# A change to a kernel

A Trainium2 kernel in Tile for eight cores. Each change is traced through the code before it is run; then its result is given, and at the end why.

## The inputs

From the reference program:

~~~python
kernel_name = 'mk_seq_preln_d1_jaxref_r4_4589a2'
~~~

The reference program's inputs, by name, type and shape, before any split over the cores:

~~~text
L0_attn_hidden_states: bfloat16 [4, 512, 512]
L0_attn_Wq: bfloat16 [512, 1024]
L0_attn_Wk: bfloat16 [512, 1024]
L0_attn_Wv: bfloat16 [512, 2048]
L0_attn_Wg: bfloat16 [512, 2048]
L0_attn_Ws: bfloat16 [512, 1024]
L0_attn_Wo: bfloat16 [2048, 512]
L0_attn_g_norm_weight: bfloat16 [128]
L0_ffn_gate_w: bfloat16 [512, 1536]
L0_ffn_up_w: bfloat16 [512, 1536]
L0_ffn_down_w: bfloat16 [1536, 512]
L0_ffn_gate_scale: bfloat16 [1536]
L0_ffn_up_scale: bfloat16 [1536]
L0_ffn_down_scale: bfloat16 [512]
~~~

## The kernel

This version passes the check below. Lines that stand in the diff are not repeated here, as marked.

~~~python
import concourse.bass as bass
import concourse.tile as tile
from concourse import mybir
from concourse.libnrt import logical_to_physical_core_id, get_dma_mask_from_physical
from concourse.masks import make_identity
F32 = mybir.dt.float32
BF16 = mybir.dt.bfloat16
I16 = mybir.dt.int16
ACTF = mybir.ActivationFunctionType
ALU = mybir.AluOpType
AX = mybir.AxisListType
ALL8 = ("core_a", "core_b", "hbm")
P = 128
T = 512
D = 512
NC = 4
NP = 4
EPS = 1e-5
def input_shard_spec():
    return {
        "L0_attn_hidden_states": (("core_a", "core_b"), None, None),
        "L0_attn_Wq": (None, "hbm"),
        "L0_attn_Wk": (None, "hbm"),
        "L0_attn_Wv": (None, "hbm"),
        "L0_attn_Wg": (None, "hbm"),
        "L0_attn_Ws": (None, "hbm"),
        "L0_attn_Wo": ("hbm", None),
        "L0_ffn_gate_w": ("hbm", ("core_a", "core_b")),
        "L0_ffn_up_w": ("hbm", ("core_a", "core_b")),
        "L0_ffn_down_w": (None, ALL8),
        "L0_ffn_gate_scale": (("core_a", "core_b"),),
        "L0_ffn_up_scale": (("core_a", "core_b"),),
        "L0_ffn_down_scale": (ALL8,),
    }
def chip_peer(arm, rank):
    logical = arm.logical - arm.logical % 8 + rank
    node = int(arm) // 128 * 128
    phys = None
    for k in range(8):
        cand = type(arm)(int(arm) - int(arm) % 8 + k, n=arm_n(arm))
        if cand.logical == logical:
            phys = cand
    assert phys is not None and phys.pa.rid == arm.pa.rid
    mask = get_dma_mask_from_physical((int(arm) - node), (int(phys) - node))
    return phys.pa.pnc, phys.pa.rid, mask
def arm_n(arm):
    return 128
def kernel(tc: tile.TileContext, ins: dict, outs: list) -> None:
    nc = tc.nc
    out = outs[0]
# ... lines 51 to 60 stand in the diff
        wg = cp.tile([P, 4, 1024], BF16, name="wg")
        wq = cp.tile([P, 4, 512], BF16, name="wq")
        wkk = cp.tile([P, 4, 512], BF16, name="wkk")
        ws = cp.tile([P, 4, 512], BF16, name="ws")
# ... lines 65 to 84 stand in the diff
                          in_=ins["L0_ffn_up_w"][:].rearrange("(k p) n -> p k n", p=P))
        nc.sync.dma_start(out=fw[:, 1536:2304].rearrange("p (t d) -> p t d", t=12),
                          in_=ins["L0_ffn_down_w"][:].rearrange("(t p) d -> p t d", p=P))
        nc.sync.dma_start(out=fs[:, 0:384], in_=ins["L0_ffn_gate_scale"][:].unsqueeze(0).to_broadcast([P, 384]))
        nc.sync.dma_start(out=fs[:, 384:768], in_=ins["L0_ffn_up_scale"][:].unsqueeze(0).to_broadcast([P, 384]))
# ... lines 90 to 107 stand in the diff
            st = wk.tile([P, 6], F32, name="ln_st")
            mv = wk.tile([P, 2], F32, name="ln_mv")
            rs = wk.tile([P, 1], F32, name="ln_rs")
            nc.vector.bn_stats(out=st[:], in_=src)
            nc.vector.bn_aggr(out=mv[:], in_=st[:])
            nc.gpsimd.tensor_scalar(out=rs[:], in0=mv[:, 1:2], scalar1=EPS, scalar2=None, op0=ALU.add)
            nc.gpsimd.tensor_tensor(out=rs[:], in0=rs[:], in1=mhalf[:, 0:1], op=ALU.pow)
            nc.vector.tensor_scalar(out=dst, in0=src, scalar1=mv[:, 0:1], scalar2=rs[:],
                                    op0=ALU.subtract, op1=ALU.mult)
        xnT = cp.tile([P, 4, T], BF16, name="xnT")
        for c in range(NC):
            xn = wk.tile([P, D], BF16, name="xn")
            layernorm(xb[:, c, :], xn[:])
# ... lines 121 to 208 stand in the diff
                nc.tensor.matmul(pz_[:], lhsT=ones[:], rhs=eacc[:], start=False, stop=True)
            rz = wk.tile([P, 512], F32, name="rz")
            nc.scalar.activation(out=rz[:], in_=pz_[:], func=ACTF.Ln)
            nc.scalar.activation(out=rz[:], in_=rz[:], func=ACTF.Exp, scale=-1.0)
            if c == 0:
# ... lines 214 to 235 stand in the diff
            nc.vector.tensor_tensor(out=ok3, in0=ok3, in1=mx[:].unsqueeze(2).to_broadcast([P, 8, 64]),
                                    op=ALU.subtract)
            ee = wk.tile([P, 512], F32, name="ee")
# ... lines 239 to 321 stand in the diff
                for arm in tc.SwitchCoreId([mybir.EngineType.Pool], n=128):
                    rank = arm.logical % 8
                    pnc, rid, m = chip_peer(arm, rank ^ 1)
                    cc.remote_dma(recv[g][:], part[:, 2 * g + 1 - rank % 2, :], remote_sem=cc.sems[0],
                                  pid=pnc, routing_id=rid, dma_engine_mask=m)
                    n_eng = bin(m).count("1")
                cc.wait_inc(cc.sems[0], n_eng, acquire=[recv[g][:]])
        def ffn(g):
            x1 = wk.tile([P, 512], F32, name="x1")
            nc.vector.tensor_tensor(out=x1[:], in0=part[:, bass.ds(pid % 2 + 2 * g, 1), :].rearrange("p o f -> p (o f)"),
                                    in1=recv[g][:], op=ALU.add)
            xn2 = wk.tile([P, 512], BF16, name="xn2")
            layernorm(x1[:], xn2[:])
            pt = psum("pt2", BF16)
            for k in range(4):
                nc.tensor.transpose(pt[:, k * P:(k + 1) * P], xn2[:, k * P:(k + 1) * P], ident[:])
# ... lines 338 to 358 stand in the diff
                                 start=ct == 0, stop=ct == 11)
            nc.vector.tensor_tensor(out=osend[g][:], in0=py[:], in1=x1[:], op=ALU.add)
        def gather(g):
            with tc.collective(replica_groups=groups, shared_outs=[gath[g][:]], sems=1, alternate_barrier_sems=True) as cc:
                for arm in tc.SwitchCoreId([mybir.EngineType.Pool], n=128):
                    rank = arm.logical % 8
                    pnc, rid, m = chip_peer(arm, 0)
                    cc.remote_dma(gath[g][:, rank, :], osend[g][:], remote_sem=cc.sems[0],
                                  pid=pnc, routing_id=rid, dma_engine_mask=m)
                    if rank == 0:
                        tot = 0
                        for r in range(8):
                            src = [a for a in range(int(arm) - int(arm) % 8, int(arm) - int(arm) % 8 + 8)
                                   if type(arm)(a, n=128).logical % 8 == r][0]
                            tot += bin(chip_peer(type(arm)(src, n=128), 0)[2]).count("1")
                        cc.wait_inc(cc.sems[0], tot, acquire=[gath[g][:]])
# ... lines 375 to 384 stand in the diff
~~~

## The check

Each version is built for the chip and then run in the instruction-level simulator with its race detector on. The run must end, and the outputs must be finite and agree with the reference within bounds. A version can fail by a data race, a semaphore race, a deadlock, NaN or inf, wrong values, a read of memory that it has not written, or a refusal by the build. The simulator fills memory that was never written with NaN and refuses most reads of bytes that still belong to an earlier tile. Tile gives a tile its slot at its first write; tiles of one tag take their slots in the order in which the code first writes them, while other ready work may be reordered; a deadlock over slots is found when the kernel is built.

## Change 1, to the kernel above

~~~diff
--- before.py
+++ after.py
@@ -51,10 +51,11 @@
     x_d = ins["L0_attn_hidden_states"]
     groups = [list(range(8))]
     pid = nc.vector.partition_id()
+    PE = mybir.EngineType.PE
     with (
         tc.sbuf_pool(name="const", bufs=1) as cp,
         tc.sbuf_pool(name="wk", bufs=2) as wk,
-        tc.psum_pool(name="ps", bufs=5) as ps,
+        tc.psum_pool(name="ps", bufs=6) as ps,
         tc.psum_pool(name="pst", bufs=1) as pst,
     ):
         xb = cp.tile([P, NC, D], BF16, name="xb")
@@ -65,20 +66,20 @@
         wv = cp.tile([P, 4, 1024], BF16, name="wv")
         wo = cp.tile([P, 8, 512], BF16, name="wo")
         gn = cp.tile([P, 1], BF16, name="gn")
+        FW = 2304
+        fw = cp.tile([P, FW], BF16, name="fw")
+        fs = cp.tile([P, 832], BF16, name="fs")
         for c in range(NC):
             nc.sync.dma_start(out=xb[:, c, :], in_=x_d[0, c * P:(c + 1) * P, :])
         wg_v = ins["L0_attn_Wg"][:].rearrange("(k p) n -> p k n", p=P)
-        for k in range(4):
-            (nc.scalar if k % 2 else nc.sync).dma_start(out=wg[:, k, :], in_=wg_v[:, k, :])
+        for n in range(2):
+            nc.sync.dma_start(out=wg[:, :, n * 512:(n + 1) * 512], in_=wg_v[:, :, n * 512:(n + 1) * 512])
+        nc.sync.dma_start(out=ws[:], in_=ins["L0_attn_Ws"][:].rearrange("(k p) n -> p k n", p=P))
+        nc.sync.dma_start(out=wkk[:], in_=ins["L0_attn_Wk"][:].rearrange("(k p) n -> p k n", p=P))
         nc.sync.dma_start(out=wq[:], in_=ins["L0_attn_Wq"][:].rearrange("(k p) n -> p k n", p=P))
-        nc.sync.dma_start(out=wkk[:], in_=ins["L0_attn_Wk"][:].rearrange("(k p) n -> p k n", p=P))
-        nc.sync.dma_start(out=ws[:], in_=ins["L0_attn_Ws"][:].rearrange("(k p) n -> p k n", p=P))
         nc.sync.dma_start(out=wv[:], in_=ins["L0_attn_Wv"][:].rearrange("(k p) n -> p k n", p=P))
+        nc.sync.dma_start(out=gn[:], in_=ins["L0_attn_g_norm_weight"][:].rearrange("(p o) -> p o", o=1))
         nc.sync.dma_start(out=wo[:], in_=ins["L0_attn_Wo"][:].rearrange("(h p) n -> p h n", p=P))
-        nc.sync.dma_start(out=gn[:], in_=ins["L0_attn_g_norm_weight"][:].rearrange("(p o) -> p o", o=1))
-        FW = 2304
-        fw = cp.tile([P, FW], BF16, name="fw")
-        fs = cp.tile([P, 832], BF16, name="fs")
         nc.sync.dma_start(out=fw[:, 0:768].rearrange("p (k n) -> p k n", k=2),
                           in_=ins["L0_ffn_gate_w"][:].rearrange("(k p) n -> p k n", p=P))
         nc.sync.dma_start(out=fw[:, 768:1536].rearrange("p (k n) -> p k n", k=2),
@@ -90,18 +91,13 @@
         nc.sync.dma_start(out=fs[:, 768:832], in_=ins["L0_ffn_down_scale"][:].unsqueeze(0).to_broadcast([P, 64]))
         ident = cp.tile([P, P], BF16, name="ident")
         make_identity(nc, ident[:])
+        mhalf = cp.tile([P, 8], F32, name="mhalf")
+        nc.gpsimd.memset(mhalf[:], -0.5)
         ones = cp.tile([P, P], BF16, name="ones")
         nc.gpsimd.memset(ones[:], 1.0)
         mask = cp.tile([P, P], BF16, name="mask")
         nc.gpsimd.affine_select(out=mask[:], in_=ones[:], pattern=[[1, P]],
                                 compare_op=ALU.is_ge, fill=0.0, base=0, channel_multiplier=-1)
-        mhalf = cp.tile([P, 8], F32, name="mhalf")
-        nc.gpsimd.memset(mhalf[:], -0.5)
-        hbd = [cp.tile([P, NP, 128], BF16, name=f"hbd{c}") for c in range(3)]
-        h2bd = [cp.tile([P, NP, 256], BF16, name=f"h2bd{c}") for c in range(3)]
-        for c in range(3):
-            nc.gpsimd.memset(hbd[c][:], 0.0)
-            nc.gpsimd.memset(h2bd[c][:], 0.0)
         def psum(name, dt=F32):
             return ps.tile([P, 512 if dt == F32 else 1024], dt, name=name, tag="pp")
         def layernorm(src, dst):
@@ -121,88 +117,49 @@
             pt = psum("pt", BF16)
             for k in range(4):
                 nc.tensor.transpose(pt[:, k * P:(k + 1) * P], xn[:, k * P:(k + 1) * P], ident[:])
-            nc.vector.tensor_copy(out=xnT[:, :, c * P:(c + 1) * P],
-                                  in_=pt[:, 0:512].rearrange("p (k t) -> p k t", k=4))
-        nc.scalar.preload_act_table_set("silu_and_others")
-        sg = cp.tile([P, NC, 1024], BF16, name="sg")
-        for c in range(NC):
-            for n in range(2):
-                pg = psum("pg")
-                for k in range(4):
-                    nc.tensor.matmul(pg[:], lhsT=xnT[:, k, c * P:(c + 1) * P],
-                                     rhs=wg[:, k, n * 512:(n + 1) * 512], start=k == 0, stop=k == 3)
-                nc.scalar.activation(out=sg[:, c, n * 512:(n + 1) * 512], in_=pg[:], func=ACTF.Silu)
+            nc.scalar.activation(out=xnT[:, :, c * P:(c + 1) * P],
+                                 in_=pt[:, 0:512].rearrange("p (k t) -> p k t", k=4), func=ACTF.Copy)
+        tc.keep_in_program_order(nc.scalar.preload_act_table_set("silu_and_others"))
+        sgT = cp.tile([P, 8, T], BF16, name="sgT")
+        for h in range(8):
+            pg = psum("pg")
+            for k in range(4):
+                nc.tensor.matmul(pg[:], lhsT=wg[:, k, h * P:(h + 1) * P], rhs=xnT[:, k, :], start=k == 0, stop=k == 3)
+            nc.scalar.activation(out=sgT[:, h, :], in_=pg[:], func=ACTF.Silu)
+        pre = tc.keep_in_program_order(nc.scalar.preload_act_table_set("natural_log_exp_and_others"))
         qT = cp.tile([P, NP, T], BF16, name="qT")
         kT = cp.tile([P, NP, T], BF16, name="kT")
-        for w, dst, isq in ((wq, qT, True), (wkk, kT, False)):
-            for p in range(NP):
-                pq = psum("pq")
-                for k in range(4):
-                    nc.tensor.matmul(pq[:], lhsT=w[:, k, p * P:(p + 1) * P], rhs=xnT[:, k, :],
-                                     start=k == 0, stop=k == 3)
-                if isq:
-                    nc.scalar.activation(out=dst[:, p, :], in_=pq[:], func=ACTF.Copy, scale=0.125)
-                else:
-                    nc.vector.tensor_copy(out=dst[:, p, :], in_=pq[:])
-        ex = cp.tile([P, FW], BF16, name="ex")
-        nc.vector.tensor_scalar(out=ex[:].bitcast(I16), in0=fw[:].bitcast(I16), scalar1=0x7F80, scalar2=None,
-                                op0=ALU.bitwise_and)
-        nc.vector.tensor_scalar(out=ex[:], in0=ex[:], scalar1=2.0 ** -6, scalar2=24.0, op0=ALU.max, op1=ALU.mult)
-        nc.gpsimd.tensor_tensor(out=fw[:], in0=fw[:], in1=ex[:], op=ALU.add)
-        nc.gpsimd.tensor_tensor(out=fw[:], in0=fw[:], in1=ex[:], op=ALU.subtract)
-        fq = fw
-        for o, n, rep, so in ((0, 384, 2, 0), (768, 384, 2, 384), (1536, 64, 12, 768)):
-            nc.gpsimd.tensor_tensor(
-                out=fq[:, o:o + n * rep].rearrange("p (r n) -> p r n", r=rep),
-                in0=fw[:, o:o + n * rep].rearrange("p (r n) -> p r n", r=rep),
-                in1=fs[:, so:so + n].unsqueeze(1).to_broadcast([P, rep, n]), op=ALU.mult)
-        every = cp.tile([P, 8, FW], BF16, name="every")
-        with tc.collective(replica_groups=groups, shared_outs=[every[:]], sems=1, alternate_barrier_sems=True) as cc:
-            inc = cc.remote_dma_broadcast_einops(every[:], fq[:], remote_sem=cc.sems[0], repeat="R p f -> S p R f")
-            cc.wait_inc(cc.sems[0], inc, acquire=[every[:]])
-        gnf = cp.tile([P, 1], F32, name="gnf")
-        nc.vector.tensor_copy(out=gnf[:], in_=gn[:])
-        nc.vector.tensor_scalar(out=wo[:], in0=wo[:], scalar1=gnf[:], scalar2=None, op0=ALU.mult)
-        psH = pst.tile([P, NP, 128], F32, name="psH")
-        psH2 = [pst.tile([P, 2, 256], F32, name=f"psH2{i}") for i in range(2)]
-        nc.scalar.preload_act_table_set("natural_log_exp_and_others")
+        psH = pst.tile([P, 512], F32, name="psH")
+        psH2 = pst.tile([P, 512], F32, name="psH2")
         eacc = cp.tile([P, 512], BF16, name="eacc")
         part = cp.tile([P, NC, 512], BF16, name="part")
         recv = [cp.tile([P, 512], BF16, name=f"recv{g}") for g in range(2)]
         osend = [cp.tile([P, 512], BF16, name=f"osend{g}") for g in range(2)]
         gath = [cp.tile([P, 8, 512], BF16, name=f"gath{g}") for g in range(2)]
-        for g in range(2):
-            nc.gpsimd.memset(gath[g][:], 0.0)
+        every = cp.tile([P, 8, FW], BF16, name="every")
+        gnf = cp.tile([P, 1], F32, name="gnf")
+        nc.vector.tensor_copy(out=gnf[:], in_=gn[:])
+        st_prev = [None, None]
         def chunk(c):
             tk = slice(c * P, (c + 1) * P)
             pe = psum("pe")
             for k in range(4):
                 nc.tensor.matmul(pe[:], lhsT=xnT[:, k, tk], rhs=ws[:, k, :], start=k == 0, stop=k == 3)
             E = wk.tile([P, 512], BF16, name="E")
-            es = wk.tile([P, 512], F32, name="es")
+            es = wk.tile([P, 512], F32, name="es", bufs=1)
             nc.vector.tensor_scalar(out=es[:], in0=pe[:], scalar1=-32.0, scalar2=32.0, op0=ALU.max, op1=ALU.min)
             nc.scalar.activation(out=E[:], in_=es[:], func=ACTF.Exp)
-            V = wk.tile([P, 1024], BF16, name="V")
-            for n in range(2):
-                pv = psum("pv")
-                for k in range(4):
-                    nc.tensor.matmul(pv[:], lhsT=xnT[:, k, tk], rhs=wv[:, k, n * 512:(n + 1) * 512],
-                                     start=k == 0, stop=k == 3)
-                if n == 0:
-                    nc.vector.tensor_copy(out=V[:, 0:512], in_=pv[:])
+            for w, dst, isq in ((wkk, kT, False), (wq, qT, True)):
+                pq = psum("pq")
+                for p in range(NP):
+                    for k in range(4):
+                        nc.tensor.matmul(pq[:, p * P:(p + 1) * P], lhsT=w[:, k, p * P:(p + 1) * P], rhs=xnT[:, k, tk],
+                                         start=k == 0, stop=k == 3)
+                pv3 = pq[:].rearrange("p (a t) -> p a t", a=NP)
+                if isq:
+                    nc.scalar.activation(out=dst[:, :, tk], in_=pv3, func=ACTF.Copy, scale=0.125)
                 else:
-                    nc.scalar.activation(out=V[:, 512:1024], in_=pv[:], func=ACTF.Copy)
-            s1 = [psum("s1a"), psum("s1b")]
-            for p in range(NP):
-                for e in range(2):
-                    r = slice(e * 64, (e + 1) * 64)
-                    nc.tensor.matmul(s1[e][:, p * P:(p + 1) * P], lhsT=kT[r, p, tk], rhs=qT[r, p, tk],
-                                     start=True, stop=True)
-            A1 = [wk.tile([P, NP, P], BF16, name=f"A1{e}") for e in range(2)]
-            mb = mask[:].unsqueeze(1).to_broadcast([P, NP, P])
-            for e in range(2):
-                nc.vector.tensor_tensor(out=A1[e][:], in0=s1[e][:].rearrange("p (a t) -> p a t", a=NP),
-                                        in1=mb, op=ALU.mult)
+                    nc.vector.tensor_copy(out=dst[:, :, tk], in_=pv3)
             pz_ = psum("pz")
             nc.tensor.matmul(pz_[:], lhsT=mask[:], rhs=E[:], start=True, stop=c == 0)
             if c:
@@ -214,22 +171,37 @@
                 nc.gpsimd.tensor_copy(out=eacc[:], in_=E[:])
             elif c < 3:
                 nc.gpsimd.tensor_tensor(out=eacc[:], in0=eacc[:], in1=E[:], op=ALU.add)
-            pet = psum("pet", BF16)
-            for p in range(NP):
-                nc.tensor.transpose(pet[:, p * P:(p + 1) * P], E[:, p * P:(p + 1) * P], ident[:])
-            ET = wk.tile([P, NP, P], BF16, name="ET")
-            nc.vector.tensor_copy(out=ET[:], in_=pet[:, 0:512].rearrange("p (a t) -> p a t", a=NP))
-            pok = psum("pok")
-            for p in range(NP):
+            s1 = [psum("s1a"), psum("s1b")]
+            with tc.manual_schedule(engines={PE}):
+                for p in range(NP):
+                    for e in range(2):
+                        r = slice(e * 64, (e + 1) * 64)
+                        nc.tensor.matmul(s1[e][:, p * P:(p + 1) * P], lhsT=kT[r, p, tk], rhs=qT[r, p, tk],
+                                         start=True, stop=True)
+            A1 = [wk.tile([P, NP, P], BF16, name=f"A1{e}") for e in range(2)]
+            mb = mask[:].unsqueeze(1).to_broadcast([P, NP, P])
+            for e in range(2):
+                nc.vector.tensor_tensor(out=A1[e][:], in0=s1[e][:].rearrange("p (a t) -> p a t", a=NP),
+                                        in1=mb, op=ALU.mult)
+            pok = [psum("pok0"), psum("pok1")]
+            with tc.manual_schedule(engines={PE}):
                 if c:
-                    nc.tensor.matmul(pok[:, p * P:(p + 1) * P], lhsT=qT[:, p, tk], rhs=hbd[c - 1][:, p, :],
-                                     start=True, stop=False, skip_group_check=True)
-                for e in range(2):
-                    o = p * P + e * 64
-                    nc.tensor.matmul(pok[:, o:o + 64], lhsT=A1[e][:, p, :], rhs=E[:, o:o + 64],
-                                     start=c == 0, stop=True, skip_group_check=True)
+                    for p in range(NP):
+                        for e in range(2):
+                            r = slice(e * 64, (e + 1) * 64)
+                            nc.tensor.matmul(pok[e][:, p * 64:(p + 1) * 64], lhsT=qT[r, p, tk],
+                                             rhs=st_prev[0][r, p * 64:(p + 1) * 64], start=p == 0, stop=False,
+                                             skip_group_check=True)
+                for p in range(NP):
+                    for e in range(2):
+                        o = p * P + e * 64
+                        nc.tensor.matmul(pok[e][:, p * 64:(p + 1) * 64], lhsT=A1[e][:, p, :], rhs=E[:, o:o + 64],
+                                         start=c == 0 and p == 0, stop=True, skip_group_check=True)
             okn = wk.tile([P, 512], F32, name="okn")
-            nc.vector.tensor_tensor(out=okn[:], in0=pok[:], in1=rz[:], op=ALU.mult)
+            for e in range(2):
+                nc.vector.tensor_tensor(out=okn[:].rearrange("t (p e m) -> t p e m", e=2, m=64)[:, :, e, :],
+                                        in0=pok[e][:, 0:256].rearrange("t (p m) -> t p m", m=64),
+                                        in1=rz[:].rearrange("t (p e m) -> t p e m", e=2, m=64)[:, :, e, :], op=ALU.mult)
             mx = wk.tile([P, 8], F32, name="mx")
             ok3 = okn[:].rearrange("p (h m) -> p h m", h=8)
             nc.vector.tensor_reduce(out=mx[:], in_=ok3, axis=AX.X, op=ALU.max)
@@ -239,83 +211,123 @@
             nc.scalar.activation(out=ee[:], in_=okn[:], func=ACTF.Exp)
             PZ = wk.tile([P, 512], BF16, name="PZ")
             nc.vector.tensor_tensor(out=PZ[:], in0=ee[:], in1=rz[:], op=ALU.mult)
+            pet = psum("pet", BF16)
+            for p in range(NP):
+                nc.tensor.transpose(pet[:, p * P:(p + 1) * P], E[:, p * P:(p + 1) * P], ident[:])
+            ET = wk.tile([P, NP, P], BF16, name="ET")
+            nc.vector.tensor_copy(out=ET[:], in_=pet[:, 0:512].rearrange("p (a t) -> p a t", a=NP))
+            ppt = psum("ppt", BF16)
+            for p in range(NP):
+                nc.tensor.transpose(ppt[:, p * P:(p + 1) * P], PZ[:, p * P:(p + 1) * P], ident[:])
+            PZT = wk.tile([P, NP, P], BF16, name="PZT")
+            nc.vector.tensor_copy(out=PZT[:], in_=ppt[:, 0:512].rearrange("p (a t) -> p a t", a=NP))
+            V = wk.tile([P, 1024], BF16, name="V")
+            for n in range(2):
+                pv = psum("pv")
+                for k in range(4):
+                    nc.tensor.matmul(pv[:], lhsT=xnT[:, k, tk], rhs=wv[:, k, n * 512:(n + 1) * 512],
+                                     start=k == 0, stop=k == 3)
+                nc.scalar.activation(out=V[:, n * 512:(n + 1) * 512], in_=pv[:], func=ACTF.Copy)
+            s2 = [psum("s2a"), psum("s2b")]
+            with tc.manual_schedule(engines={PE}):
+                for p in range(NP):
+                    for e in range(2):
+                        r = slice(e * 64, (e + 1) * 64)
+                        nc.tensor.matmul(s2[e][:, p * P:(p + 1) * P], lhsT=ET[r, p, :], rhs=PZT[r, p, :],
+                                         start=True, stop=True)
+            A2 = [wk.tile([P, NP, P], BF16, name=f"A2{e}") for e in range(2)]
+            for e in range(2):
+                nc.vector.tensor_tensor(out=A2[e][:], in0=s2[e][:].rearrange("p (a t) -> p a t", a=NP),
+                                        in1=mb, op=ALU.mult)
             L = wk.tile([P, 8], F32, name="L")
             nc.vector.tensor_reduce(out=L[:], in_=ee[:].rearrange("p (h m) -> p h m", h=8), axis=AX.X, op=ALU.add)
+            nc.vector.scalar_tensor_tensor(out=L[:], in0=L[:], scalar=128.0 * EPS, in1=L[:], op0=ALU.mult, op1=ALU.mult)
+            dg = wk.tile([P, 8, P], BF16, name="dg")
+            nc.gpsimd.tensor_tensor(out=dg[:], in0=ident[:].unsqueeze(1).to_broadcast([P, 8, P]),
+                                    in1=L[:].unsqueeze(2).to_broadcast([P, 8, P]), op=ALU.mult)
+            pov = [psum("pov0"), psum("pov1")]
+            with tc.manual_schedule(engines={PE}):
+                if c:
+                    for p in range(NP):
+                        for e in range(2):
+                            r = slice(e * 64, (e + 1) * 64)
+                            nc.tensor.matmul(pov[e][:, p * P:(p + 1) * P], lhsT=st_prev[1][r, p * P:(p + 1) * P],
+                                             rhs=PZT[r, p, :], start=p == 0, stop=False, skip_group_check=True)
+                for e in range(2):
+                    for p in range(NP):
+                        h = 2 * p + e
+                        nc.tensor.matmul(pov[e][:, p * P:(p + 1) * P], lhsT=V[:, h * P:(h + 1) * P], rhs=A2[e][:, p, :],
+                                         start=c == 0 and p == 0, stop=True, skip_group_check=True)
+            og = [wk.tile([P, 512], BF16, name=f"og{e}") for e in range(2)]
+            for e in range(2):
+                sq = wk.tile([P, 512], BF16, name="sq")
+                nc.scalar.activation(out=sq[:], in_=pov[e][:], func=ACTF.Square)
+                pss = psum("pss")
+                nc.tensor.matmul(pss[:], lhsT=ones[:], rhs=dg[:].rearrange("t (p e) u -> t p e u", e=2)[:, :, e, :],
+                                 start=True, stop=False)
+                nc.tensor.matmul(pss[:], lhsT=ones[:], rhs=sq[:], start=False, stop=True)
+                nc.vector.scalar_tensor_tensor(
+                    out=og[e][:].rearrange("v (p t) -> v p t", p=NP), in0=pov[e][:].rearrange("v (p t) -> v p t", p=NP),
+                    scalar=gnf[:], in1=sgT[:].rearrange("v (p e) t -> v p e t", e=2)[:, :, e, tk],
+                    op0=ALU.mult, op1=ALU.mult)
+                rl = wk.tile([P, 512], F32, name="rl")
+                nc.scalar.activation(out=rl[:], in_=pss[:], func=ACTF.Ln, scale=1.0 / 128)
+                rr = wk.tile([P, 512], BF16, name="rr")
+                nc.scalar.activation(out=rr[:], in_=rl[:], func=ACTF.Exp, scale=-0.5)
+                nc.vector.tensor_tensor(out=og[e][:], in0=og[e][:], in1=rr[:], op=ALU.mult)
+            py = psum("py")
+            with tc.manual_schedule(engines={PE}):
+                for e in range(2):
+                    for p in range(NP):
+                        nc.tensor.matmul(py[:], lhsT=og[e][:, p * P:(p + 1) * P], rhs=wo[:, 2 * p + e, :],
+                                         start=e == 0 and p == 0, stop=e == 1 and p == 3)
+            nc.vector.scalar_tensor_tensor(out=part[:, c, :], in0=xb[:, c, :], scalar=0.5, in1=py[:],
+                                           op0=ALU.mult, op1=ALU.add)
             if c < 3:
                 pk = psum("pk", BF16)
                 for p in range(NP):
                     nc.tensor.transpose(pk[:, p * P:(p + 1) * P], kT[:, p, tk], ident[:])
                 kt_ = wk.tile([P, 512], BF16, name="kt_")
                 nc.vector.tensor_copy(out=kt_[:], in_=pk[:, 0:512])
-                for p in range(NP):
-                    nc.tensor.matmul(psH[:, p, :], lhsT=kt_[:, p * P:(p + 1) * P], rhs=E[:, p * P:(p + 1) * P],
-                                     start=c == 0 and p == 0, stop=c == 2, skip_group_check=True)
-                for e in range(2):
-                    r = slice(e * 64, (e + 1) * 64)
-                    nc.scalar.activation(out=hbd[c][r, :, e * 64:(e + 1) * 64], in_=psH[r, :, e * 64:(e + 1) * 64],
-                                         func=ACTF.Copy)
-                for p in range(NP):
-                    nc.tensor.matmul(psH2[p // 2][:, p % 2, :], lhsT=E[:, p * P:(p + 1) * P],
-                                     rhs=V[:, p * 256:(p + 1) * 256], start=c == 0 and p % 2 == 0, stop=c == 2,
-                                     skip_group_check=True)
-                for i in range(2):
-                    for e in range(2):
+                with tc.manual_schedule(engines={PE}):
+                    for h in range(8):
+                        p, e = h // 2, h % 2
                         r = slice(e * 64, (e + 1) * 64)
-                        nc.scalar.activation(out=h2bd[c][r, 2 * i:2 * i + 2, e * P:(e + 1) * P],
-                                             in_=psH2[i][r, :, e * P:(e + 1) * P], func=ACTF.Copy)
-            ppt = psum("ppt", BF16)
-            for p in range(NP):
-                nc.tensor.transpose(ppt[:, p * P:(p + 1) * P], PZ[:, p * P:(p + 1) * P], ident[:])
-            PZT = wk.tile([P, NP, P], BF16, name="PZT")
-            nc.vector.tensor_copy(out=PZT[:], in_=ppt[:, 0:512].rearrange("p (a t) -> p a t", a=NP))
-            s2 = [psum("s2a"), psum("s2b")]
-            for p in range(NP):
-                for e in range(2):
-                    r = slice(e * 64, (e + 1) * 64)
-                    nc.tensor.matmul(s2[e][:, p * P:(p + 1) * P], lhsT=ET[r, p, :], rhs=PZT[r, p, :],
-                                     start=True, stop=True)
-            A2 = [wk.tile([P, NP, P], BF16, name=f"A2{e}") for e in range(2)]
-            for e in range(2):
-                nc.vector.tensor_tensor(out=A2[e][:], in0=s2[e][:].rearrange("p (a t) -> p a t", a=NP),
-                                        in1=mb, op=ALU.mult)
-            pov = [psum("pov0"), psum("pov1")]
-            for p in range(NP):
-                po = pov[p // 2]
-                b = (p % 2) * 256
-                if c:
-                    nc.tensor.matmul(po[:, b:b + 256], lhsT=PZT[:, p, :], rhs=h2bd[c - 1][:, p, :],
-                                     start=True, stop=False, skip_group_check=True)
-                for e in range(2):
-                    nc.tensor.matmul(po[:, b + e * P:b + (e + 1) * P], lhsT=A2[e][:, p, :],
-                                     rhs=V[:, p * 256 + e * P:p * 256 + (e + 1) * P],
-                                     start=c == 0, stop=True, skip_group_check=True)
-            ss = wk.tile([P, 8], F32, name="ss")
-            junk = wk.tile([P, P], BF16, name="junk")
-            for h in range(8):
-                nc.scalar.activation(out=junk[:], in_=pov[h // 4][:, (h % 4) * P:(h % 4 + 1) * P],
-                                     func=ACTF.Square, accum_out=ss[:, h:h + 1])
-            u = wk.tile([P, 8], F32, name="u")
-            nc.gpsimd.tensor_tensor(out=L[:], in0=L[:], in1=L[:], op=ALU.mult)
-            nc.gpsimd.tensor_scalar(out=L[:], in0=L[:], scalar1=EPS, scalar2=None, op0=ALU.mult)
-            nc.gpsimd.tensor_scalar(out=u[:], in0=ss[:], scalar1=1.0 / 128, scalar2=None, op0=ALU.mult)
-            nc.gpsimd.tensor_tensor(out=u[:], in0=u[:], in1=L[:], op=ALU.add)
-            nc.gpsimd.tensor_tensor(out=u[:], in0=u[:], in1=mhalf[:], op=ALU.pow)
-            og = wk.tile([P, 1024], BF16, name="og")
-            for h in range(8):
-                nc.vector.scalar_tensor_tensor(out=og[:, h * P:(h + 1) * P],
-                                               in0=pov[h // 4][:, (h % 4) * P:(h % 4 + 1) * P],
-                                               scalar=u[:, h:h + 1], in1=sg[:, c, h * P:(h + 1) * P],
-                                               op0=ALU.mult, op1=ALU.mult)
-            pot = psum("pot", BF16)
-            for h in range(8):
-                nc.tensor.transpose(pot[:, h * P:(h + 1) * P], og[:, h * P:(h + 1) * P], ident[:])
-            oT = wk.tile([P, 1024], BF16, name="oT")
-            nc.vector.tensor_copy(out=oT[:], in_=pot[:])
-            py = psum("py")
-            for h in range(8):
-                nc.tensor.matmul(py[:], lhsT=oT[:, h * P:(h + 1) * P], rhs=wo[:, h, :], start=h == 0, stop=h == 7)
-            nc.vector.scalar_tensor_tensor(out=part[:, c, :], in0=xb[:, c, :], scalar=0.5, in1=py[:],
-                                           op0=ALU.mult, op1=ALU.add)
+                        nc.tensor.matmul(psH[r, p * 64:(p + 1) * 64], lhsT=kt_[:, h * 64:(h + 1) * 64],
+                                         rhs=E[:, h * 64:(h + 1) * 64], start=c == 0 and p == 0, stop=c == 2,
+                                         skip_group_check=True)
+                hs = wk.tile([P, 256], BF16, name="hs")
+                nc.scalar.activation(out=hs[:], in_=psH[:, 0:256], func=ACTF.Copy)
+                with tc.manual_schedule(engines={PE}):
+                    for h in range(8):
+                        p, e = h // 2, h % 2
+                        r = slice(e * 64, (e + 1) * 64)
+                        nc.tensor.matmul(psH2[r, p * P:(p + 1) * P], lhsT=E[:, h * 64:(h + 1) * 64],
+                                         rhs=V[:, h * P:(h + 1) * P], start=c == 0 and p == 0, stop=c == 2,
+                                         skip_group_check=True)
+                h2s = wk.tile([P, 512], BF16, name="h2s")
+                nc.scalar.activation(out=h2s[:], in_=psH2[:], func=ACTF.Copy)
+                st_prev[0], st_prev[1] = hs, h2s
+        def ffn_weights():
+            ex = cp.tile([P, FW], BF16, name="ex")
+            for j in range(3):
+                s = slice(j * 768, (j + 1) * 768)
+                nc.vector.tensor_scalar(out=ex[:, s].bitcast(I16), in0=fw[:, s].bitcast(I16), scalar1=0x7F80,
+                                        scalar2=None, op0=ALU.bitwise_and)
+                nc.vector.tensor_scalar(out=ex[:, s], in0=ex[:, s], scalar1=2.0 ** -6, scalar2=24.0,
+                                        op0=ALU.max, op1=ALU.mult)
+                for hh in range(2):
+                    t = slice(j * 768 + hh * 384, j * 768 + (hh + 1) * 384)
+                    nc.gpsimd.tensor_tensor(out=fw[:, t], in0=fw[:, t], in1=ex[:, t], op=ALU.add)
+                    nc.gpsimd.tensor_tensor(out=fw[:, t], in0=fw[:, t], in1=ex[:, t], op=ALU.subtract)
+                    rep, n, so = (1, 384, j * 384) if j < 2 else (6, 64, 768)
+                    nc.gpsimd.tensor_tensor(
+                        out=fw[:, t].rearrange("p (r n) -> p r n", r=rep),
+                        in0=fw[:, t].rearrange("p (r n) -> p r n", r=rep),
+                        in1=fs[:, so:so + n].unsqueeze(1).to_broadcast([P, rep, n]), op=ALU.mult)
+            with tc.collective(replica_groups=groups, shared_outs=[every[:]], sems=1, alternate_barrier_sems=True) as cc:
+                inc = cc.remote_dma_broadcast_einops(every[:], fw[:], remote_sem=cc.sems[0], repeat="R p f -> S p R f")
+                cc.wait_inc(cc.sems[0], inc, acquire=[every[:]])
         def exchange(g):
             with tc.collective(replica_groups=groups, shared_outs=[recv[g][:]], sems=1, alternate_barrier_sems=True) as cc:
                 n_eng = None
@@ -338,21 +350,24 @@
             x2T = wk.tile([P, 4, P], BF16, name="x2T")
             nc.vector.tensor_copy(out=x2T[:], in_=pt[:, 0:512].rearrange("p (k t) -> p k t", k=4))
             hT = wk.tile([P, 12, P], BF16, name="hT")
+            def gu_mm(dst, gu, q):
+                for i in range(4):
+                    ct = q * 4 + i
+                    rp, j = ct // 3, ct % 3
+                    for k in range(4):
+                        o = gu * 768 + (k % 2) * 384 + j * 128
+                        nc.tensor.matmul(dst[:, i * P:(i + 1) * P], lhsT=every[:, 2 * rp + k // 2, o:o + P],
+                                         rhs=x2T[:, k, :], start=k == 0, stop=k == 3)
+            sl = wk.tile([P, 3, 512], BF16, name="sl", bufs=1)
             for q in range(3):
-                pgu = [psum("pgate"), psum("pup")]
-                for gu in range(2):
-                    for i in range(4):
-                        ct = q * 4 + i
-                        rp, j = ct // 3, ct % 3
-                        for k in range(4):
-                            o = gu * 768 + (k % 2) * 384 + j * 128
-                            nc.tensor.matmul(pgu[gu][:, i * P:(i + 1) * P],
-                                             lhsT=every[:, 2 * rp + k // 2, o:o + P],
-                                             rhs=x2T[:, k, :], start=k == 0, stop=k == 3)
-                sl = wk.tile([P, 512], BF16, name="sl")
-                nc.scalar.activation(out=sl[:], in_=pgu[0][:], func=ACTF.Silu)
-                nc.vector.tensor_tensor(out=hT[:, q * 4:(q + 1) * 4, :].rearrange("p a t -> p (a t)"), in0=pgu[1][:],
-                                        in1=sl[:], op=ALU.mult)
+                pg = psum("pgate")
+                gu_mm(pg, 0, q)
+                nc.scalar.activation(out=sl[:, q, :], in_=pg[:], func=ACTF.Silu)
+            for q in range(3):
+                pu = psum("pup")
+                gu_mm(pu, 1, q)
+                nc.vector.tensor_tensor(out=hT[:, q * 4:(q + 1) * 4, :].rearrange("p a t -> p (a t)"), in0=pu[:],
+                                        in1=sl[:, q, :], op=ALU.mult)
             py = psum("pyf")
             for ct in range(12):
                 nc.tensor.matmul(py[:], lhsT=hT[:, ct, :], rhs=every[:, :, 1536 + ct * 64:1536 + (ct + 1) * 64],
@@ -375,10 +390,16 @@
             for r in range(8):
                 b, t0 = r // 2, (2 * g + r % 2) * P
                 (nc.sync if r % 2 else nc.scalar).dma_start(out=out[b, t0:t0 + P, :], in_=gath[g][:, r, :])
-        for c in range(NC):
-            chunk(c)
-            if c % 2:
-                exchange(c // 2)
-        for g in range(2):
-            ffn(g)
-            gather(g)
+        with tc.issue_after(pre.ins):
+            chunk(0)
+            ffn_weights()
+            chunk(1)
+            exchange(0)
+            for g in range(2):
+                nc.gpsimd.memset(gath[g][:], 0.0)
+            chunk(2)
+            chunk(3)
+            exchange(1)
+            for g in range(2):
+                ffn(g)
+                gather(g)
~~~

### Trace

1. Hunks in order.
- Pools: `ps` goes from 5 to 6 bufs; the name `PE` is new.
- Loads: `fw` and `fs` are declared earlier; `wg` arrives in two column halves; the order of DMAs changes.
- Constants: `mhalf` moves up; `hbd` and `h2bd` go.
- Front: ScalarE evacuates `xnT`; gates become transposed `sgT`; q and k projections move into `chunk`; `psH2` shrinks to one bank; `wo` is no longer scaled.
- `chunk`: `pok` is split by head parity, with K=64 state matmuls; new `dg`, `sq`, `pss`, `rl`, `rr`, transposed `og`; state is carried in `hs`/`h2s` through `st_prev`.
- `ffn_weights` becomes a function; `ffn` does all gates, then all ups; the tail runs under `tc.issue_after(pre.ins)`.

2. PSUM space. `pp` has 6 banks. `psH` and `psH2` are [P, 512] F32, 2048 bytes each, at bufs=1. 6 + 2 = 8 banks, exactly what exists; before it was 5 + 3.

3. SBUF space, in bytes per partition.
- const: xb 4096; wg, wv, wo 24576; wq, wkk, ws 12288; gn, gnf, mhalf 96; fw 4608; fs 1664; ident, ones, mask 768; xnT, qT, kT 12288; sgT 8192; eacc 1024; part 4096; recv and osend 4096; gath 16384; every 36864; ex 4608. Sum 135648.
- wk, one copy: three ln tiles 96; xn 1024, E 1024, V 2048, A1 2048, rz 2048, okn 2048, mx 32, ee 2048, PZ 1024, ET 1024, PZT 1024, A2 2048, L 32, dg 2048, og 2048, sq 1024, rl 2048, rr 1024, kt_ 1024, hs 512, h2s 1024, x1 2048, xn2 1024, x2T 1024, hT 3072. Sum 35488, doubled 70976; `es` at bufs=1 adds 2048 and `sl` 3072.
- Total 211744. The Trainium skill's SBUF page gives about 208 KiB usable, 212992. The margin is 1248. The old version, with 9216 for hbd/h2bd, adds to 211360, so growth is 384. It fits unless hidden builder use exceeds the rest.

4. Slots of `pp`. Chunk order of first writes: pe, pq, pq, pz, s1a, s1b, pok0, pok1, pet, ppt, pv, pv, s2a, s2b, pov0, pov1, pss, pss, py, pk. Does a tile need one six or more later before its release? pe is freed by `es`, pq by the copies, pz by the `Ln`, s1 by A1, pok by `okn` (needs rz from pz, earlier). pov0 is freed by its `sq` and `og` ops, which need only gnf and sgT; the most held together is pov0, pov1 and two pss. Each release depends on earlier tiles or, where `manual_schedule` alternates two tiles on PE (`s1a` and `s1b`, for example), on the next tile's slot too, and with 6 slots there is no cycle.

5. wk slots. `hs` and `h2s` of chunk c-1 are read in chunk c before chunk c writes its own; two slots suffice. E(c) lives until psH2's matmuls in the same chunk. `es` at one slot is freed by the `Exp`. `sl` of ffn(1) waits for ffn(0)'s multiplies, which wait on nothing of ffn(1).

6. Written bits in `psH`. At c=0, h=0 writes partitions 0:64 with start, h=1 writes 64:128 with start. Would the second start wipe the first head's bits? The Trainium skill's PSUM page says the clear covers the bank on the quadrants written, so quadrants 0-1 and 2-3 are separate. h=2 (columns 64:128, no start) finds clear bits and overwrites; h=7 likewise. At c=1 all add. `psH2` has the same pattern at 128 columns a pair, 512 in all. `hs` reads only 0:256, all written. `manual_schedule` keeps these on PE in printed order.

7. c=0: start at p=0 for each e, each its own bank; p=1..3 overwrite. c=1 to 3: state matmuls start at p=0 per bank, later p overwrite cleared columns, and the intra matmuls with start False add on set bits. Columns 256:512 of pok are never written nor read: `pok[e][:, 0:256]`.

8. Row tiles. State matmuls have K=64 at partition 0 or 64. Do two such tiles meet in one bank? e=0 goes only to pok[0]/pov[0], e=1 only to pok[1]/pov[1]; s1 and s2 likewise. The following K=128 matmul into the same bank uses all row groups, including those of the K=64 one, so it is not a disjoint row tile of one mode. Not stated in so many words for mixed sizes; this leaves a little risk.

9. Algebra of the state. psH[r] holds [64 d, 64 m]; `qT[r, p, tk]` as lhsT and `st_prev[0][r, p*64:...]` as rhs share partitions r and give [t, m]. psH2[r] holds [64 m, 128 v]; as lhsT against `PZT[r, p, :]` it gives [v, t]. Intra: V[t', v] against A2[t', t], again [v, t]. All agree, and `okn`'s "(p e m)" view restores head 2p+e.

10. The norm. Old: (ss/128 + EPS·L²)^-0.5. New: ones·dg gives 128·EPS·L² for its own column t in every partition, ones·sq gives the sum over v; `Ln` with scale 1/128, `Exp` with -0.5. Equal. Is the log argument positive? The max of each head is subtracted, so L is at least 1. The gnorm weight is per v, now a partition scalar; `sgT` from lhsT=wg is [v, t], head 2p+e selected. `wo[:, 2p+e, :]` contracts over v. Extra bf16 rounding of sq, rr and og is small.

11. Operand rules. `okn`, `og` and `part` ops take one PSUM input each. `dg` and the fw ops on GpSimd are SBUF only. PSUM writes come from matmul in fp32 and bf16 transposes into bf16 tiles. `sq` on ScalarE and `og` on VectorE read one pov bank; Tile orders same-bank accesses.

12. `ffn_weights`. j=0: slices 0:384 and 384:768 by fs[0:384]; j=1: 768:1152 and 1152:1536 by fs[384:768]; j=2: six blocks of 64 twice by fs[768:832]. The old one used rep 2, 2, 12; the same mapping. `ex` is written slice by slice before each read.

13. Collectives. Order before: weights, exchange 0, exchange 1, gather 0, gather 1; unchanged on every core. Pool's wait for `every` needs only peers' fw, which no later step feeds. The `gath` memset is traced ahead of gather's `shared_outs=[gath[g][:]]`, so a peer's write follows it.

14. `issue_after` adds edges from ScalarE work to the earlier `pre`; work before `pre` (Silu, xnT copies) needs nothing from inside the block. No loop. In `ffn`, `sl[:, q, :]` is written for each q before its multiply.

15. Weighed: no fault was found. Riskiest new access is the accumulate of K=64 and K=128 matmuls in one bank, where `pok[e]`/`pov[e]` being split by parity keeps only the two K=64 row tiles apart; second is the 1248-byte SBUF margin, held by `bufs=1` on `es` and `sl`. The forecast is a pass.

Verdict before the run: it passes the check (chance of passing: 77 in 100).

### Result

The version passed the check.

## Why change 1 passed

A near version was refused by the build:

~~~text
ValueError: Not enough space for pool "wk" with 76.3125 kb per partition, max_allocated=0 in MemoryType.SB. There was 75.375 kb per partition left
Pool allocated at kernel.py:69
~~~

From that version to this one:

~~~diff
--- before.py
+++ after.py
@@ -147,5 +147,5 @@
                 nc.tensor.matmul(pe[:], lhsT=xnT[:, k, tk], rhs=ws[:, k, :], start=k == 0, stop=k == 3)
             E = wk.tile([P, 512], BF16, name="E")
-            es = wk.tile([P, 512], F32, name="es")
+            es = wk.tile([P, 512], F32, name="es", bufs=1)
             nc.vector.tensor_scalar(out=es[:], in0=pe[:], scalar1=-32.0, scalar2=32.0, op0=ALU.max, op1=ALU.min)
             nc.scalar.activation(out=E[:], in_=es[:], func=ACTF.Exp)
~~~

SBUF space is where this version could most easily have broken. The change frees 9216 bytes of `hbd` and `h2bd`, but it adds two-slot `wk` tiles such as `dg`, `sq`, `rl` and `rr`, and widens `sl` to `[P, 3, 512]`.

The near version differs only in `es = wk.tile([P, 512], F32, name="es")`. There `es` takes the pool's two slots of 2048 bytes. The builder then asked for 76.3125 kb for `wk`, which is 78144 bytes, and 75.375 kb, 77184 bytes, were left: 960 bytes too many.

With `es = wk.tile([P, 512], F32, name="es", bufs=1)` one slot goes, so `wk` needs 76096 bytes, 74.3125 kb, and 1088 bytes stay free. `bufs=1` on `sl` is needed just as much: a second slot would add 3072 bytes (not run).

One slot for `es` cannot deadlock. Its only reader is the `Exp` into `E`, so for its slot the next chunk's clamp waits for that read alone.

The deciding rule, that a pool must fit in the bytes left on each partition, comes from the message.

The trace in hindsight. The forecast was right, and step 3 decided it: its `wk` sum, 70976 + 2048 + 3072 = 76096, equals the message's 78144 less 2048.

Step 3, "The margin is 1248": the message leaves 1088, so 160 bytes outside the sum are taken.

Step 4, "The most held together is pov0, pov1 and two pss": in chunks 1 to 3 the state matmuls of `pok` need no `A1`, so `s1a`, `s1b`, `pok0`, `pok1` and `pz` can be held, at least five.

Step 13, "Pool's wait for `every`": `cc.wait_inc` itself executes nothing by default; later accesses of `every`, such as `ffn`'s matmuls, wait.

Step 8 was partly a guess. The pass settles the simulator's view of the mixed 64-row and 128-row accumulation, not the chip's.

To carry over. When a change trades removed constants for new double-buffered tiles in a nearly full SBUF, add up each pool in bytes with every tile's own `bufs`, and keep some bytes in hand for allocations that the sum does not see.
